# A change to a kernel

A Trainium2 kernel in raw Bass. Each change is traced through the code before it is run; then its result is given, and at the end why.

## The inputs

The reference program's inputs, by name, type and shape:

~~~text
L0_attn_a_x: float32 [8, 512, 256]
L0_attn_a_Wq: float32 [256, 1024]
L0_attn_a_Wk: float32 [256, 2048]
L0_attn_a_Wv: float32 [256, 2048]
L0_attn_a_Wb: float32 [256, 16]
L0_attn_a_Wa: float32 [256, 8]
L0_attn_a_A_log: float32 [8]
L0_attn_a_dt_bias: float32 [8]
L0_attn_a_conv_q_w: float32 [1024, 1, 4]
L0_attn_a_conv_k_w: float32 [2048, 1, 4]
L0_attn_a_conv_v_w: float32 [2048, 1, 4]
L0_attn_a_Wg: float32 [256, 1024]
L0_attn_a_norm_w: float32 [128]
L0_attn_a_Wo: float32 [1024, 256]
L0_attn_b_Wq: float32 [256, 2048]
L0_attn_b_Wk: float32 [256, 512]
L0_attn_b_Wv: float32 [256, 512]
L0_attn_b_Wg: float32 [2048, 4]
L0_attn_b_Wd: float32 [512, 4]
L0_attn_b_Wo: float32 [2048, 256]
L0_ffn_W1: float32 [512, 256]
L0_ffn_b1: float32 [512]
L0_ffn_W2: float32 [512, 512]
L0_ffn_b2: float32 [512]
L0_ffn_W3: float32 [256, 512]
L0_ffn_b3: float32 [256]
~~~

## The kernel

This version passes the check below. Parts that the changes do not touch are left out, as marked.

~~~python
from contextlib import ExitStack
import numpy as np
import concourse.bass as bass
from concourse import mybir
ACT = mybir.ActivationFunctionType
ALU = mybir.AluOpType
F32 = mybir.dt.float32
F32R = mybir.dt.float32r
AX_X = mybir.AxisListType.X
P = 128
B, L, D = 8, 512, 256
KD = D // P
TT = L // P
H = 8
NJ = 2
C = 64
NC = L // C
# ... lines 18 to 23 left out
HKV, G = 4, 4
# ... lines 25 to 37 left out
def constants():
# ... lines 39 to 54 left out
    for i, l in enumerate(LEVELS):
        s = 1 << l
        for n in range(C):
            pair = n // s
            lev[pair * 2 * s:pair * 2 * s + s, i, n] = -1.0
# ... lines 60 to 69 left out
class Chain:
    def __init__(self, eng, sem):
        self.eng, self.sem, self.n, self.base = eng, sem, 0, 0
    def link(self, ins):
        self.n += 1
        ins.then_inc(self.sem, 1)
        self.eng.wait_ge(self.sem, self.base + self.n)
# ... lines 77 to 80 left out
    def turn(self, base, n=0):
        self.base, self.n = base, n
def build_tables(nc, io, sems):
    BH = B * H
    with ExitStack() as ctx:
# ... lines 86 to 128 left out
        def _(sp):
# ... lines 130 to 146 left out
            def turn(b, par, more):
                sp.wait_ge(s["t_xT"], b + 1)
                if more:
                    load_x(b + 2, par)
                sp.wait_ge(s["t_xlo"], b + 2)
                store_rows(b, par)
                store_head(b, par)
                if more or par == 0:
                    load_head(b + 2, par)
# ... lines 156 to 158 left out
            with sp.Fori(0, B // 2 - 1) as pair:
                for par in (0, 1):
                    turn(pair * 2 + par, par, True)
# ... lines 162 to 177 left out
        def _(pool):
# ... lines 179 to 182 left out
            def split_head(h, pair, par):
                pool.wait_ge(s[f"t_wh{par}"], 16 * pair + 16)
                pool.wait_ge(s[f"t_ws{par}"], 32 * pair + 1)
# ... lines 186 to 189 left out
            with pool.Fori(0, H // 2) as pair:
                for par in (0, 1):
                    split_head(pair * 2 + par, pair, par)
            split_head(H, H // 2, 0)
        @block.tensor
        def _(pe):
            pe.wait_ge(s["t_const"], 48)
            with pe.Fori(0, B // 2) as pair:
                for par in (0, 1):
                    b = pair * 2 + par
# ... lines 200 to 222 left out
        def _(act):
# ... lines 224 to 226 left out
            with act.Fori(0, B // 2) as pair:
                for par in (0, 1):
                    b = pair * 2 + par
# ... lines 230 to 233 left out
                    act.wait_ge(s[f"t_out{par}"], 32 * pair + 1)
# ... lines 235 to 249 left out
        def _(dve):
            ch = Chain(dve, s["t_dve"])
            PER = 2 * TT
# ... lines 253 to 255 left out
            with dve.Fori(0, B // 2) as pair:
                for par in (0, 1):
                    b = pair * 2 + par
                    ch.turn(b * PER)
                    dve.wait_ge(s[f"t_x{par}"], 16 * pair + 16)
# ... lines 261 to 274 left out
                    assert PER == ch.n
                    dve.wait_ge(s["t_xhi"], b + 1)
                    V.tensor_tensor(x_lo[par][:], ps_x[:], x_hi[par][:], ALU.subtract).then_inc(s["t_xlo"], 1)
            ch.turn(B * PER)
# ... lines 279 to 305 left out
K0, K1, V0, V1, QB, GB = range(6)
NB = 6
def delta_rule(nc, io, sems):
    with ExitStack() as ctx:
# ... lines 310 to 315 left out
        HC = NC // 2
        QN = 4
# ... lines 318 to 327 left out
        kT = some(QN, "g_kT", [P, L, NJ])
        vT = sb("g_vT", [P, L, NJ])
        qT = sb("g_qT", [P, L])
# ... lines 331 to 349 left out
        S = some(2, "g_S", [P, P])
        R = sb("g_R", [P, P])
# ... lines 352 to 361 left out
        lev = [ps(f"g_lev{i}", [P, HC, P]) for i in (0, 1)]
# ... lines 363 to 366 left out
        UNITS = B * H
        BANK = {K0: r[0], K1: r[1], V0: r[2], QB: r[3], V1: r[2], GB: r[3]}
        TURN = {K0: 0, K1: 1, V0: 2, QB: 3, V1: 4, GB: 5}
        ktr_b, vtr_b, gram_b = (r[0], r[1]), (r[2], r[3]), lev
        kq_b, qtr_b = r[0], r[1]
        dm_b, dmt_b, gam_b = r[3], r[2], r[3]
        def by_chunk(bank, n=P):
            return bank[:].rearrange("p (c n) -> p c n", n=n)
        def half(m, hf):
            return m[:, hf * HC:(hf + 1) * HC, :]
# ... lines 377 to 394 left out
        START = {"d_proj": 1, "d_conv": 1, "d_silu": 2, "d_gate": 2, "d_store": 1, "d_kend": 2, "d_qg": 1, "d_at": 1, "d_on": 1,
                 "d_oT": 1, "d_U": 1, "d_L": 2, "d_bv": 2, "d_qsq": 1, "d_o": 2, "d_TU": 1, "d_zero": 1}
# ... lines 397 to 405 left out
        def _(sp):
# ... lines 407 to 415 left out
            def tables(u, par):
                sp.dma_start(tab[par][:].rearrange("p k c -> p (k c)"), io["tab_d"][:, bass.ds(u, 1), :].rearrange("p a k -> p (a k)")).then_inc(s[f"d_tab{par}"], 16)
            def weights(h, par):
                for i, piece in enumerate((w_hi, w_lo)):
                    sp.dma_start(piece[par][:].rearrange("p k n c -> p (k n) c").bitcast(F32),
                                 io["ws_d"][bass.ds(h, 1), i:i + 1].rearrange("a i p n c -> p (a i n) c")).then_inc(s[f"d_w{par}"], 16)
                sp.dma_start(taps[par][:], io["taps"][bass.ds(h, 1)].rearrange("a p n t -> p (a n) t")).then_inc(s[f"d_w{par}"], 16)
            def turn(u, q, pair, b, hp):
                par = q % 2
                store(u)
                sp.wait_ge(s["d_bv"], 2 * u + 2)
                tables(u + 1, 1 - par)
                sp.wait_ge(s["d_proj"], NB * u + 1)
                sp.wait_ge(s["d_conv"], 5 * u + 1)
# ... lines 430 to 456 left out
            for u in (UNITS, UNITS + 1, UNITS + 2):
                store(u)
            sp.wait_ge(s["d_w0"], 48 * (UNITS // 2 + 1))
            sp.wait_ge(s["d_tab0"], 16 * (UNITS // 2 + 1))
            sp.wait_ge(s["d_x"], 32 * (B + 1))
            sp.wait_ge(s["d_store"], 16 * (UNITS + 3) + 1)
        @block.tensor
        def _(pe):
            M = nc.tensor
            ident = cc["ident"]
            def project(u, par, n, pieces=(0, 1)):
                terms = [(a[par], c, k) for k in range(KD) for a, c in ((w_hi, x_hi), (w_hi, x_lo), (w_lo, x_hi))]
                for i, (a, c, k) in enumerate(terms):
                    if k not in pieces:
                        continue
                    mm = M.matmul(BANK[n][:], a[:, k, n, :], c[:, k, :], start=(i == 0), stop=(i == len(terms) - 1))
                if KD - 1 in pieces:
                    mm.then_inc(s["d_proj"], 1)
            def transposes(bank, src, n, sem):
                dst = by_chunk(bank)
                for c in range(n):
                    mm = M.transpose(dst[:, c, :], src(c), ident)
                mm.then_inc(sem, 1)
            def lev_nu(u, o, li, hf, own):
                l = LEVELS[li]
                if li == 0:
                    pe.wait_ge(s["d_TU"], 32 * u + 1)
                    if own:
                        pe.wait_ge(s["d_L"], 2 * u + 3 + hf)
                else:
                    pe.wait_ge(s["d_Tc"], NT2 * u + 2 * (li - 1) + hf + 1)
                for c in range(HC):
                    src = U[o][:, hf * HC + c, :]
                    if li == NLV - 1 and c:
                        mm = M.matmul(lev[hf][0:C, c, :], Lm[o][C:P, hf * HC + c, 0:C], U[o][C:P, hf * HC + c, :], start=True, stop=True)
                        continue
                    mm = M.matmul(lev[hf][:, c, :], Lm[o][:, hf * HC + c, :], src, start=True, stop=True)
                mm.then_inc(s["d_nu"], 1)
            def lev_un(u, li, hf):
                pe.wait_ge(s["d_nus"], NL2 * u + 2 * li + hf + 1)
                for c in range(HC):
                    rows = C if li == NLV - 1 and c else P
                    mm = M.matmul(lev[hf][0:rows, c, :].rearrange("p (j n) -> p j n", j=2), T[0:rows, hf * HC + c, 0:rows],
                                  nu[0:rows, hf * HC + c, :].unsqueeze(1).to_broadcast([rows, 2, C]), start=True, stop=True)
                mm.then_inc(s["d_un"], 1)
            def lev_T(u, o, li, hf):
                pe.wait_ge(s["d_U"], NL2 * u + 1 + 2 * li + hf + 1)
                for c in range(HC):
                    rows = C if li == NLV - 2 and c else P
                    mm = M.transpose(lev[hf][0:rows, c, 0:rows], U[o][0:rows, hf * HC + c, 0:rows], ident[0:rows, 0:rows])
                mm.then_inc(s["d_T"], 1)
            def spread_end(u):
                pe.wait_ge(s["d_gm"], u + 1)
                M.matmul(dm_b[:], rep[:, 1, :], gsum[:, 1], start=True, stop=True).then_inc(s["d_dm"], 1)
            def spread_read(u):
                M.matmul(dmt_b[:], rep[:, 2, :], gsum[:, 0], start=True, stop=True).then_inc(s["d_dm"], 1)
            def spread_start(u):
                pe.wait_ge(s["d_exp"], 3 * u + 1)
                M.matmul(gam_b[:], rep[:, 0, :], gsum[:, 0], start=True, stop=True).then_inc(s["d_dm"], 1)
            def chain_ks(u, q, c):
                pe.wait_ge(s["d_S"], (NC - 1) * u + c)
                keys = kT[(q + 2) % QN][:].rearrange("p (c t) j -> p c (t j)", c=NC)
                M.matmul(chn[:, 0, :], keys[:, c, :], S[c % 2][:], start=True, stop=True).then_inc(s["d_ks"], 1)
            def chain_u(u, par, c):
                if c == 0:
                    pe.wait_ge(s["d_oT"], u + 1)
                    pe.wait_ge(s["d_U"], NL2 * u + 1)
                else:
                    pe.wait_ge(s["d_R"], (NC - 1) * u + c)
                M.matmul(chn[:, 1, :], U[par][:, c, :], bv[par][:, 0, :] if c == 0 else R[:], start=True, stop=True).then_inc(s["d_u"], 1)
            def chain_s(u, q, c, made):
                if c == 0:
                    pe.wait_ge(s["d_kend"], 2 * made - 1)
                    pe.wait_ge(s["d_qg"], made)
                    pe.wait_ge(s["d_at"], made)
                    pe.wait_ge(s["d_on"], u + 1)
                pe.wait_ge(s["d_us"], NC * u + c + 1)
                if c < NC - 1:
                    M.matmul(chn[:, 2, :], kend[(q + 2) % QN][:, c, :], us[:], start=True, stop=True).then_inc(s["d_ds"], 1)
                dst = ob[:, c // 2, :]
                mm = M.matmul(dst, at[q % 2][:, c, :], us[:], start=(c % 2 == 0), stop=False)
                if c:
                    mm = M.matmul(dst, qg[q % 2][:, c, :], S[c % 2][:], start=False, stop=(c % 2 == 1))
                if c == NC - 1:
                    mm.then_inc(s["d_o"], 1)
            def turn(u, q, pair, b, hp, own=True, inverse=True):
                par = q % 2
# ... lines 544 to 661 stand in the diff
                    pe.wait_ge(s[f"d_w{1 - par}"], 48 * (pair + par) + 48)
                    pe.wait_ge(s["d_at"], u + 2)
                    project(u + 1, 1 - par, K0)
                if inverse:
                    lev_un(u, 2, 0)
                    lev_un(u, 2, 1)
                pe.wait_ge(s["d_on"], u + 2)
                for m in range(TT):
                    mm = M.transpose(chn[:, m, :], on[:, m, :], ident)
                mm.then_inc(s["d_ot"], 1)
            pe.wait_ge(s["d_const"], 32)
            pe.wait_ge(s["d_zero"], 1)
            pe.wait_ge(s["d_rep"], 1)
# ... lines 675 to 680 stand in the diff
            project(0, 0, K0)
            units(pe, turn)
            turn(UNITS, 0, None, None, None, own=False)
            turn(UNITS + 1, 1, None, None, None, own=False, inverse=False)
        @block.scalar
        def _(act):
            A = nc.scalar.activation
            def silu(u, q, n):
                act.wait_ge(s["d_conv"], 5 * u + TURN[n] + 2)
                dst = {K0: kT[q][:, :, 0], K1: kT[q][:, :, 1], V0: vT[:, :, 0], V1: vT[:, :, 1], QB: qT[:]}[n]
                if n == K0:
                    act.wait_ge(s["d_o"], u + 1)
                A(dst, conv[TURN[n] % 2][:], ACT.Silu).then_inc(s["d_silu"], 1)
            def first_tap(u, par, n):
                act.wait_ge(s["d_silu"], 5 * u + TURN[n] + 1)
                act.wait_ge(s["d_proj"], NB * u + 1 + TURN[n] + 1)
                A(conv[TURN[n] % 2][:], BANK[n][:], ACT.Copy, scale=taps[par][:, n, CONV - 1:CONV]).then_inc(s["d_tap"], 1)
            def copy_u(u, c):
                act.wait_ge(s["d_u"], NC * u + c + 1)
                A(us[:], chn[:, 1, :], ACT.Copy).then_inc(s["d_us"], 1)
            def copy_T(u, li, hf):
                act.wait_ge(s["d_T"], NT2 * u + 2 * li + hf + 1)
                if li == NLV - 2:
                    A(half(T, hf)[0:C, :, 0:C], lev[hf][0:C, :, 0:C], ACT.Copy).then_inc(s["d_Tc"], 1)
                else:
                    A(blk(half(T, hf), LEVELS[li], 0), blk(lev[hf][:], LEVELS[li], 0), ACT.Copy).then_inc(s["d_Tc"], 1)
            def decay_end(u):
                act.wait_ge(s["d_dm"], 3 * u + 1)
                A(dm[:].rearrange("p c n -> p (c n)"), dm_b[:], ACT.Exp).then_inc(s["d_exp"], 1)
            def decay_read(u, par):
                act.wait_ge(s["d_dm"], 3 * u + 2)
                A(dmt[par][:].rearrange("p c n -> p (c n)"), dmt_b[:], ACT.Exp).then_inc(s["d_exp"], 1)
            def decay_start(u, par):
                act.wait_ge(s["d_dm"], 3 * u + 3)
                A(gam[par][:], gam_b[:], ACT.Exp).then_inc(s["d_exp"], 1)
            def squares(u, hf):
                act.wait_ge(s["d_ktr"], 2 * u + 1 + hf)
                for c in range(hf * HC, (hf + 1) * HC):
                    ins = A(sq[:, c, :], by_chunk(ktr_b[hf])[:, c - hf * HC, :], ACT.Square, accum_out=ss[:, c:c + 1])
# ... lines 720 to 749 stand in the diff
                copy_u(u, 5)
                if own:
# ... lines 752 to 761 stand in the diff
                    act.wait_ge(s["d_qg"], u + 1)
                    decay_start(u + 1, 1 - par)
                copy_u(u, 7)
                if own:
                    act.wait_ge(s["d_rk2"], u + 1)
                    A(rk[:], rk2[:], ACT.Sqrt).then_inc(s["d_rk"], 1)
                act.wait_ge(s["d_o"], u + 3)
                A(osq[:], ob[:], ACT.Square).then_inc(s["d_osq"], 1)
                if inverse:
                    copy_T(u, 1, 0)
                    copy_T(u, 1, 1)
                act.wait_ge(s["d_oden"], u + 1)
                A(osd[:], oden[:], ACT.Sqrt).then_inc(s["d_osd"], 1)
                if own:
                    act.wait_ge(s["d_qtr"], u + 1)
# ... lines 777 to 787 stand in the diff
        @block.vector
# ... lines 789 to 795 stand in the diff
                for k in range(first, last):
                    tap = taps[par][:, n, CONV - 1 - k:CONV - k]
                    if k == 1:
                        dve.wait_ge(s["d_tap"], 5 * u + TURN[n] + 1)
                    else:
                        dve.wait_ge(ch.sem, ch.base + conv_link[0])
                    ins = V.scalar_tensor_tensor(out=y[:, k:L], in0=x[:, 0:L - k], scalar=tap, in1=y[:, k:L], op0=ALU.mult, op1=ALU.add)
                    if k < CONV - 1:
                        conv_link[0] = ch.mark(ins)
                    else:
                        ins.then_inc(s["d_conv"], 1)
            conv_link = [0]
            def lev_mask(u, li, hf):
                l = LEVELS[li]
                dve.wait_ge(s["d_nu"], NL2 * u + 2 * li + hf + 1)
                mask = packed(levels[:, li, :].unsqueeze(1).to_broadcast([P, HC, C]), l)
                V.tensor_tensor(packed(half(nu, hf), l), blk(lev[hf][:], l, 1), mask, ALU.mult).then_inc(s["d_nus"], 1)
            def lev_add(u, o, li, hf):
                l = LEVELS[li]
                dst = blk(half(U[o], hf), l, 1)
                dve.wait_ge(s["d_un"], NL2 * u + 2 * li + hf + 1)
                rows = C if li == NLV - 1 else P
                V.tensor_tensor(dst[0:rows], dst[0:rows], packed(lev[hf][:, :, 0:C], l)[0:rows], ALU.add).then_inc(s["d_U"], 1)
            def chain_R(u, q, c):
                dve.wait_ge(s["d_ks"], (NC - 1) * u + c)
                V.scalar_tensor_tensor(out=R[:], in0=chn[:, 0, :], scalar=ctab[(q + 2) % QN][:, 0, c:c + 1], in1=bv[q % 2][:, c, :],
                                       op0=ALU.mult, op1=ALU.add).then_inc(s["d_R"], 1)
            def chain_S(u, q, c):
                dve.wait_ge(s["d_ds"], (NC - 1) * u + c + 1)
                if c == 0:
                    ins = V.tensor_copy(S[1][:], chn[:, 2, :])
                else:
                    ins = V.scalar_tensor_tensor(out=S[(c + 1) % 2][:], in0=S[c % 2][:], scalar=ctab[(q + 2) % QN][:, 1, c:c + 1], in1=chn[:, 2, :],
                                                 op0=ALU.mult, op1=ALU.add)
                ins.then_inc(s["d_S"], 1)
            def lower(u, par, hf):
                if hf == 0:
                    dve.wait_ge(s["d_dp"], 2 * u + 2)
                dve.wait_ge(s["d_gram"], 2 * u + 1 + hf)
                V.tensor_tensor(half(Lm[par], hf).rearrange("p c (t j) -> p c t j", j=NJ), gram_b[hf][:].rearrange("p c (t j) -> p c t j", j=NJ),
                                half(dm, hf).unsqueeze(3).to_broadcast([P, HC, C, NJ]), ALU.mult).then_inc(s["d_L"], 1)
            def end_keys(u, q, hf):
# ... lines 838 to 906 stand in the diff
                ch.link(V.tensor_reduce(oss[:], osq[:], AX_X, ALU.add))
                V.scalar_tensor_tensor(out=oden[:], in0=oss[:], scalar=1.0 / P, in1=qden[(q + 2) % QN][:], op0=ALU.mult, op1=ALU.add).then_inc(s["d_oden"], 1)
                if own:
                    dve.wait_ge(s["d_rk"], u + 1)
                    ch.link(V.tensor_tensor(bk[:], rk[:], tab[par][:, 0, :], ALU.mult))
                    for hf in (0, 1):
                        dve.wait_ge(s["d_vtr"], 2 * u + 1 + hf)
                        V.tensor_tensor(half(bv[par], hf), by_chunk(vtr_b[hf]), bk[:, hf * HC:(hf + 1) * HC].unsqueeze(2).to_broadcast([P, HC, P]),
                                        ALU.mult).then_inc(s["d_bv"], 1)
                dve.wait_ge(s["d_osd"], u + 1)
                ch.link(V.reciprocal(orec[:], osd[:]))
                V.tensor_tensor(on[:], ob[:], orec[:].unsqueeze(2).to_broadcast([P, TT, P]), ALU.mult).then_inc(s["d_on"], 1)
                if own:
                    dve.wait_ge(s["d_kq"], u + 1)
                    dve.wait_ge(s["d_dp"], 2 * u + 1)
                    V.tensor_tensor(own_half(at[par]), pairs(by_chunk(kq_b, C)), pairs(dmt[par][:]), ALU.mult).then_inc(s["d_at"], 1)
# ... lines 923 to 928 stand in the diff
                dve.wait_ge(s["d_ot"], u + 1)
                dve.wait_ge(s["d_store"], 16 * u + 17)
                V.scalar_tensor_tensor(out=oT[:], in0=chn[:].rearrange("p m n -> p (m n)"), scalar=norm_w[:], in1=gate[(q + 2) % QN][:],
                                       op0=ALU.mult, op1=ALU.mult).then_inc(s["d_oT"], 1)
                if own:
                    dve.wait_ge(s["d_qsq"], u + 2)
                    V.tensor_scalar(qden[q][:], ssq[:], NORM_GUARD, P * LN_EPS, ALU.max, ALU.mult)
                if own and PER != ch.n:
                    raise ValueError(f"links of one turn: {ch.n}")
            for t in (oT, *kT, *kend, *bv, *U):
                V.memset(t[:], 0.0)
            V.memset(scrap[:, 31:32], 0.0).then_inc(s["d_zero2"], 1)
# ... lines 941 to 949 stand in the diff
            ch = Chain(pool, s["d_sub"])
            STEPS = 2 * (SM - 2) + 2
            def sums(u, pair, par):
                pool.wait_ge(s[f"d_tab{par}"], 16 * pair + 16)
                g = tab[par][:, 4, :].unsqueeze(2).to_broadcast([P, NC, C])
                G.tensor_tensor(gsum[:, 0], g, cc["le"].unsqueeze(1).to_broadcast([P, NC, C]), ALU.mult)
                G.tensor_tensor(gsum[:, 1], g, cc["gt"].unsqueeze(1).to_broadcast([P, NC, C]), ALU.mult).then_inc(s["d_gm"], 1)
            def substitute(u):
                pool.wait_ge(s["d_D"], 16 * u + 16)
                for k in range(1, SM - 1):
                    shape = [NSM, SM - 1 - k, k]
                    rest = small[:, k + 1:SM, 0:k]
                    ch.link(G.tensor_tensor(prod[:, 0:SM - 1 - k, 0:k], small[:, k + 1:SM, k:k + 1].to_broadcast(shape),
                                            small[:, k:k + 1, 0:k].to_broadcast(shape), ALU.mult))
                    ch.link(G.tensor_tensor(rest, rest, prod[:, 0:SM - 1 - k, 0:k], ALU.subtract))
                block_of = lambda name: cc[name][0:NSM].rearrange("p (i j) -> p i j", j=SM)
                ch.link(G.tensor_tensor(prod[:], small[:], block_of("below"), ALU.mult))
                G.tensor_tensor(inv[:, 0], prod[:], block_of("unit"), ALU.add)
                G.tensor_tensor(inv[:, 1], prod[:].rearrange("p i j -> p j i"), block_of("unit"), ALU.add).then_inc(s["d_X"], 1)
            def turn(u, q, pair, b, hp):
                par = q % 2
                ch.turn(u * STEPS)
                bc = lambda a: a.unsqueeze(2).to_broadcast([P, NC, C])
                pool.wait_ge(s["d_exp"], 3 * u + 2)
                G.tensor_tensor(dmt[par][:], dmt[par][:], cc["reach"].unsqueeze(1).to_broadcast([P, NC, C]), ALU.mult).then_inc(s["d_dp"], 1)
                pool.wait_ge(s["d_exp"], 3 * u + 3)
                sums(u + 1, pair + par, 1 - par)
                pool.wait_ge(s["d_rk2"], u + 1)
                ch.link(G.tensor_tensor(bk2[:], tab[par][:, 0, :], rk2[:], ALU.mult))
                G.tensor_tensor(dm[:], dm[:], bc(bk2[:]), ALU.mult).then_inc(s["d_dp"], 1)
                G.tensor_tensor(ctab[q][:, 0, :], tab[par][:, 1, :], rk2[:], ALU.mult)
                G.tensor_tensor(ctab[q][:, 1, :], tab[par][:, 2, :], cc["ones"][:, 0:NC], ALU.mult)
                substitute(u)
                pool.wait_ge(s["d_silu"], 5 * u + 6)
                pool.wait_ge(s["d_o"], u + 3)
                span = lambda t: t[:].rearrange("p (i e n) -> p i e n", e=2, n=C)
                G.tensor_tensor(own_half(qg[par]), span(qT), span(gam[par]), ALU.mult).then_inc(s["d_qg"], 1)
                assert ch.n == STEPS
# ... lines 988 to 1001 left out
D_SEMS = ["d_const", "d_zero", "d_zero2", "d_x", "d_w0", "d_w1", "d_tab0", "d_tab1", "d_store", "d_blank", "d_Ls", "d_D", "d_X", "d_XT", "d_TU", "d_sub",
          "d_proj", "d_tap", "d_rep", "d_gm", "d_dm", "d_exp", "d_conv", "d_silu", "d_gate", "d_ktr", "d_ksq", "d_rk2", "d_rk",
          "d_qtr", "d_qsq", "d_vtr", "d_bv", "d_kq", "d_at", "d_gram", "d_L", "d_dp",
          "d_kend", "d_qg", "d_nu", "d_nus", "d_un", "d_U", "d_T", "d_Tc",
          "d_ks", "d_R", "d_u", "d_us", "d_ds", "d_S", "d_o", "d_osq", "d_oden", "d_osd", "d_on", "d_ot", "d_oT", "d_dve"]
def feed_forward(nc, io, sems, p, src, dst, delta_out):
    with ExitStack() as ctx:
# ... lines 1009 to 1079 left out
            def turn(b, par, first, more):
                if more == 2:
                    sp.wait_ge(s["xb"], b + 1)
                    sp.wait_ge(s["xn"], b + 1)
                    load(b + 2, par)
                    if delta_out:
                        sp.wait_ge(s["o_lo"], H * b + 2 * H)
                        load_heads(b + 2)
                if not first:
                    store(b - 1, 1 - par)
# ... lines 1090 to 1138 left out
            def turn(b, par, first, more):
                if first:
                    pe.wait_ge(s["w_lo"], READY["w1_in"])
                layer_one(b, first)
                if first:
                    pe.wait_ge(s["w_lo"], READY["w3_in"])
                else:
                    layer_three(b - 1)
                if more and delta_out:
                    project_out(b + 1, first)
                pe.wait_ge(s["h1_lo"], N1 * b + N1)
                for n in range(N2):
                    if more and n == N2 - 1:
                        turn_rows(b + 1)
                    layer_two(n)
# ... lines 1154 to 1161 left out
        def _(act):
# ... lines 1163 to 1208 left out
            def split(i):
                pair, raw, name = weights[i]
                act.wait_ge(s[name], 16)
                A(flat(pair[0]), raw[:, 0:pair[0].shape[1] * pair[0].shape[2]], ACT.Copy).then_inc(s["w_hi"], 1)
# ... lines 1213 to 1229 left out
        def _(dve):
            V = nc.vector
            ch = Chain(dve, s["dve"])
            ADD = 2 if delta_out else 0
            PER = TT + 1 + TT + ADD
            def norm(b, par):
                ch.turn(b * PER)
# ... lines 1237 to 1253 left out
                assert ch.n == PER
# ... lines 1255 to 1292 left out
            def split(i):
                pair, raw, _ = weights[i]
                dve.wait_ge(s["w_hi"], i + 1)
                V.tensor_tensor(flat(pair[1]), raw[:, 0:pair[0].shape[1] * pair[0].shape[2]], flat(pair[0]), ALU.subtract).then_inc(s["w_lo"], 1)
# ... lines 1297 to 1310 left out
        def _(pool):
            G = nc.gpsimd
# ... lines 1313 to 1319 left out
            def turn(b, par, first, more):
                if more:
                    keep(b + 1, 1 - par, first)
# ... lines 1323 to 1328 left out
def attention(nc, io, sems, src, dst):
    with ExitStack() as ctx:
# ... lines 1331 to 1340 left out
        NQ, NK = HKV * G, HKV
# ... lines 1342 to 1344 left out
        LAST = B * HKV - 1
# ... lines 1346 to 1359 left out
        kT, v = two("kT", [P, L]), two("v", [P, TT, NK * P])
        vt_hi, vt_lo = (sb(f"vt_{i}", [TAIL, NK * P], F32R) for i in ("hi", "lo"))
        qT, pr = two("qT", [P, L]), two("pr", [P, TT, L])
# ... lines 1363 to 1452 left out
        def _(pe):
# ... lines 1454 to 1484 left out
            def scores(t, g, tp_, fresh=False):
                j = G * t + g
                pe.wait_ge(s["qT"], j + 1)
                if g == 0:
                    pe.wait_ge(s["kT"], t + 1)
                for i in range(TT):
                    if not (fresh and i < 2):
                        pe.wait_ge(s["lg"], TT * j + i - 1)
                    M.matmul(sc[i % 2][:, 0:width(i)], qT[g % 2][:, i * P:(i + 1) * P], kT[tp_][:, 0:width(i)], start=True, stop=True).then_inc(s["sc"], 1)
# ... lines 1494 to 1532 left out
            def turn(b, bp, n, t, begin, more):
# ... lines 1534 to 1539 left out
                pe.wait_ge(s["qT"], G * t + 2)
# ... lines 1541 to 1565 left out
                if nxt:
# ... lines 1567 to 1569 left out
                    pe.wait_ge(s["qT"], G * t + 3)
                    key(t + 1, there, nb)
                scores(t, 2, here)
                if nxt:
                    pe.wait_ge(s["kT"], t + 2)
                else:
                    pe.wait_ge(s["qT"], G * t + 3)
# ... lines 1577 to 1593 left out
                if nxt:
                    pe.wait_ge(s["qT"], G * t + 4)
# ... lines 1596 to 1604 left out
                if nxt:
                    scores(t + 1, 0, there)
                    pe.wait_ge(s["qT"], G * t + 5)
# ... lines 1608 to 1635 left out
            pe.wait_ge(s["kT"], 1)
# ... lines 1637 to 1643 left out
            pe.wait_ge(s["qT"], 1)
# ... lines 1645 to 1647 left out
            values(LAST, HKV - 1, 3, 1)
            pe.wait_ge(s["wo1"], 8 * B * HKV)
            pe.wait_ge(s["xadd"], 2 * LAST)
            project_out(LAST, 1, 0)
            pe.wait_ge(s["xadd"], 2 * LAST + 1)
            project_out(LAST, 1, 1)
        @block.scalar
        def _(act):
# ... lines 1656 to 1674 left out
            def key(t, tp_):
                act.wait_ge(s["k"], t + 1)
                A(kT[tp_][:], pa[:], ACT.Copy).then_inc(s["kT"], 1)
# ... lines 1678 to 1741 left out
            head_out(LAST, 1, 3)
        @block.vector
        def _(dve):
# ... lines 1745 to 1747 left out
            PER, PRO = 3 * G, 7
# ... lines 1749 to 1794 left out
            def query(t, g):
                dve.wait_ge(s["q"], G * t + g + 1)
                V.tensor_copy(qT[g % 2][:], pa[:]).then_inc(s["qT"], 1)
# ... lines 1798 to 1816 left out
            def normalise(t, g):
                ch.turn(PER * t, 3 * g)
# ... lines 1819 to 1913 left out
            add_out(LAST, 1, 0)
            add_out(LAST, 1, 1)
# ... lines 1916 to 1928 left out
            def turn(b, bp, n, t, begin, more):
                nxt = more or n < HKV - 1
                nb = 1 - bp if n == HKV - 1 else bp
                if nxt:
                    if not begin:
                        pool.wait_ge(s["lg"], G * TT * t)
                    else:
                        pool.wait_ge(s["gd"], 1)
                    spread(1 - n % 2, (n + 1) % HKV, nb, 8 * b - 8 * bp + 16 if n < HKV - 1 else 8 * b + 8 * bp + 16)
            spread(0, 0, 0, 16)
            loop(pool, turn)
ATTN_SEMS = ["xl", "x0", "x1", "in", "w", "wv", "wo0", "wo1", "out0", "out1", "kept", "kb0", "kb1",
             "gd", "gd_hi", "gd_lo", "tr", "x_hi", "x_lo", "gt", "gc", "sig", "keep", "vp", "v", "vtp", "vt_hi", "vt_lo", "w_hi", "w_lo", "wv_hi", "wv_lo",
             "mv", "std", "xn", "k", "kT", "q", "qT", "sc", "lg", "ex", "nrm", "ptr", "pta", "ptv", "pv", "oT", "fl", "ftr", "frow",
# ... lines 1943 to 1950 left out
def build(nc, io):
    for names, stage in STAGES:
        with ExitStack() as ctx:
            sems = {n: ctx.enter_context(nc.semaphore(n)) for n in names}
            stage(nc, io, sems)
            if stage is not STAGES[-1][1]:
# ... lines 1957 to 2008 left out
~~~

## The check

Each version is built for the chip and then run in the instruction-level simulator with its race detector on. The run must end, and the outputs must be finite and agree with the reference within bounds. A version can fail by a data race, a semaphore race, a deadlock, NaN or inf, wrong values, a read of memory that it has not written, or a refusal by the build. The simulator fills memory that was never written with NaN and refuses most reads of bytes that still belong to an earlier tile. The race detector takes semaphore waits and drains, with what follows from them, as order. Queue order serves between TensorE's matmuls and transposes, except in the row-tile case below; on another engine it does not order a compute instruction's write after an earlier compute instruction's read, whatever the distance. It also counts as data races, when nothing orders them, two engines on one PSUM bank and 32-partition quadrant, reads included; two matmuls from different row tiles of one tiling mode into one bank and quadrant; and two Pool instructions in which different Q7 cores both read or both write the same 16 partitions, the cores being counted from each operand's start partition. A wait on an engine's compute instruction covers its earlier compute instructions. Most reads of SBUF or PSUM bytes last written under another tensor's name are refused, padding included.

## Change 1, to the kernel above

~~~diff
--- before.py
+++ after.py
@@ -544,118 +544,121 @@
                 o = 1 - par
                 made = u + 1 if inverse else u
                 keys = lambda x: x[:].rearrange("p (c t) j -> p c (t j)", c=NC)
-                chain_u(u, par, 0)
-                if own:
-                    pe.wait_ge(s["d_qsq"], u + 1)
-                    project(u, par, K1)
-                chain_s(u, q, 0, made)
-                if own:
-                    pe.wait_ge(s["d_bv"], 2 * u + 1)
-                    project(u, par, V0, (0,))
-                chain_ks(u, q, 1)
-                if own:
-                    project(u, par, V0, (1,))
-                chain_u(u, par, 1)
-                if own:
-                    pe.wait_ge(s["d_bv"], 2 * u + 2)
-                    project(u, par, QB, (0,))
-                chain_s(u, q, 1, made)
-                if own:
-                    project(u, par, QB, (1,))
-                chain_ks(u, q, 2)
-                if own:
-                    pe.wait_ge(s["d_silu"], 5 * u + 4)
-                    transposes(ktr_b[0], lambda c: keys(kT[q])[:, c, :], HC, s["d_ktr"])
-                chain_u(u, par, 2)
-                if own:
-                    transposes(ktr_b[1], lambda c: keys(kT[q])[:, HC + c, :], HC, s["d_ktr"])
                 def gram(hf):
                     for c in range(HC):
                         k = keys(kT[q])[:, hf * HC + c, :]
                         mm = M.matmul(gram_b[hf][:, c, :], k, k, start=True, stop=True)
                     mm.then_inc(s["d_gram"], 1)
-                chain_s(u, q, 2, made)
-                if own:
-                    gram(0)
-                chain_ks(u, q, 3)
-                if own:
-                    gram(1)
-                chain_u(u, par, 3)
-                if own:
-                    pe.wait_ge(s["d_conv"], 5 * u + 4)
-                    project(u, par, V1, (0,))
-                chain_s(u, q, 3, made)
-                if own:
-                    project(u, par, V1, (1,))
-                chain_ks(u, q, 4)
-                if own:
-                    pe.wait_ge(s["d_conv"], 5 * u + 5)
-                    project(u, par, GB, (0,))
-                chain_u(u, par, 4)
-                if own:
-                    project(u, par, GB, (1,))
-                chain_s(u, q, 4, made)
-                if inverse:
-                    lev_nu(u, o, 0, 0, own)
-                chain_ks(u, q, 5)
-                if inverse:
-                    lev_nu(u, o, 0, 1, own)
-                if own:
-                    pe.wait_ge(s["d_gate"], u + 3)
-                    spread_end(u + 1)
-                chain_u(u, par, 5)
-                if inverse:
-                    lev_un(u, 0, 0)
-                chain_s(u, q, 5, made)
-                if inverse:
-                    lev_un(u, 0, 1)
-                chain_ks(u, q, 6)
-                if inverse:
-                    lev_T(u, o, 0, 0)
-                    lev_T(u, o, 0, 1)
-                if own:
-                    pe.wait_ge(s["d_conv"], 5 * u + 6)
-                    spread_read(u + 1)
-                chain_u(u, par, 6)
-                if own:
-                    spread_start(u + 1)
                 def read_out(hf):
                     dst = by_chunk(kq_b, C)
                     for c in range(hf * HC, (hf + 1) * HC):
                         mm = M.matmul(dst[:, c, :], keys(kT[q])[:, c, :], qT[:, c * C:(c + 1) * C], start=True, stop=True)
                     return mm
-                if inverse:
-                    lev_nu(u, o, 1, 0, own)
-                chain_s(u, q, 6, made)
-                if inverse:
-                    lev_nu(u, o, 1, 1, own)
-                chain_ks(u, q, 7)
+                if own:
+                    pe.wait_ge(s["d_qsq"], u + 1)
+                    project(u, par, K1)
+                chain_u(u, par, 0)
+                if own:
+                    pe.wait_ge(s["d_bv"], 2 * u + 1)
+                    project(u, par, V0, (0,))
+                chain_s(u, q, 0, made)
+                if own:
+                    project(u, par, V0, (1,))
+                chain_ks(u, q, 1)
+                if own:
+                    pe.wait_ge(s["d_bv"], 2 * u + 2)
+                    project(u, par, QB, (0,))
+                chain_u(u, par, 1)
+                if own:
+                    project(u, par, QB, (1,))
+                chain_s(u, q, 1, made)
+                if own:
+                    pe.wait_ge(s["d_silu"], 5 * u + 4)
+                    transposes(ktr_b[0], lambda c: keys(kT[q])[:, c, :], HC, s["d_ktr"])
+                chain_ks(u, q, 2)
+                if own:
+                    transposes(ktr_b[1], lambda c: keys(kT[q])[:, HC + c, :], HC, s["d_ktr"])
+                chain_u(u, par, 2)
+                if own:
+                    gram(0)
+                chain_s(u, q, 2, made)
+                if own:
+                    gram(1)
+                chain_ks(u, q, 3)
+                if own:
+                    pe.wait_ge(s["d_conv"], 5 * u + 4)
+                    project(u, par, V1, (0,))
+                chain_u(u, par, 3)
+                if own:
+                    project(u, par, V1, (1,))
+                chain_s(u, q, 3, made)
+                if own:
+                    pe.wait_ge(s["d_conv"], 5 * u + 5)
+                    project(u, par, GB, (0,))
+                chain_ks(u, q, 4)
+                if own:
+                    project(u, par, GB, (1,))
+                chain_u(u, par, 4)
                 if own:
                     pe.wait_ge(s["d_silu"], 5 * u + 6)
                     pe.wait_ge(s["d_kend"], 2 * u + 3)
+                    pe.wait_ge(s["d_ksq"], 2 * u + 1)
                     read_out(0)
+                chain_s(u, q, 4, made)
+                if own:
+                    read_out(1).then_inc(s["d_kq"], 1)
+                chain_ks(u, q, 5)
+                if inverse:
+                    lev_nu(u, o, 0, 0, own)
+                chain_u(u, par, 5)
+                if inverse:
+                    lev_nu(u, o, 0, 1, own)
+                chain_s(u, q, 5, made)
+                if inverse:
+                    lev_un(u, 0, 0)
+                chain_ks(u, q, 6)
+                if inverse:
+                    lev_un(u, 0, 1)
+                if own:
+                    pe.wait_ge(s["d_gate"], u + 3)
+                    spread_end(u + 1)
+                chain_u(u, par, 6)
+                if own:
+                    pe.wait_ge(s["d_conv"], 5 * u + 6)
+                    spread_read(u + 1)
+                if inverse:
+                    lev_T(u, o, 0, 0)
+                chain_s(u, q, 6, made)
+                if inverse:
+                    lev_T(u, o, 0, 1)
+                if own:
+                    spread_start(u + 1)
+                if inverse:
+                    lev_nu(u, o, 1, 0, own)
+                chain_ks(u, q, 7)
+                if inverse:
+                    lev_nu(u, o, 1, 1, own)
                 chain_u(u, par, 7)
                 if inverse:
                     lev_un(u, 1, 0)
                 chain_s(u, q, 7, made)
                 if inverse:
                     lev_un(u, 1, 1)
-                if own:
-                    read_out(1).then_inc(s["d_kq"], 1)
-                if inverse:
-                    lev_T(u, o, 1, 0)
-                    lev_T(u, o, 1, 1)
                 if own:
                     pe.wait_ge(s["d_silu"], 5 * u + 7)
                     pe.wait_ge(s["d_exp"], 3 * u + 6)
                     transposes(vtr_b[0], lambda c: keys(vT)[:, c, :], HC, s["d_vtr"])
+                if inverse:
+                    lev_T(u, o, 1, 0)
+                    lev_T(u, o, 1, 1)
+                if own:
                     transposes(vtr_b[1], lambda c: keys(vT)[:, HC + c, :], HC, s["d_vtr"])
+                    pe.wait_ge(s["d_kend"], 2 * u + 4)
+                    pe.wait_ge(s["d_ksq"], 2 * u + 2)
+                    transposes(qtr_b, lambda m: qT[:, m * P:(m + 1) * P], TT, s["d_qtr"])
                 if inverse:
                     lev_nu(u, o, 2, 0, own)
                     lev_nu(u, o, 2, 1, own)
-                if own:
-                    pe.wait_ge(s["d_kend"], 2 * u + 4)
-                    transposes(qtr_b, lambda m: qT[:, m * P:(m + 1) * P], TT, s["d_qtr"])
                 if own:
                     if hp * QN + q == H - 1:
                         pe.wait_ge(s["d_x"], 32 * b + 64)
@@ -675,6 +678,7 @@
             spread_end(0)
             spread_read(0)
             spread_start(0)
+            pe.wait_ge(s["d_exp"], 3)
             pe.wait_ge(s["d_x"], 32)
             pe.wait_ge(s["d_w0"], 48)
             pe.wait_ge(s["d_at"], 1)
@@ -720,30 +724,26 @@
                 ins.then_inc(s["d_ksq"], 1)
             def turn(u, q, pair=None, b=None, hp=None, own=True, inverse=True):
                 par = q % 2
-                if own:
-                    act.wait_ge(s[f"d_w{par}"], 48 * pair + 48)
-                    first_tap(u, par, K0)
                 copy_u(u, 0)
                 if own:
                     first_tap(u, par, K1)
-                copy_u(u, 1)
-                if own:
                     silu(u, q, K0)
                     first_tap(u, par, V0)
+                copy_u(u, 1)
                 if own:
                     silu(u, q, K1)
-                copy_u(u, 2)
-                if own:
                     first_tap(u, par, QB)
                     squares(u, 0)
+                copy_u(u, 2)
+                if own:
                     squares(u, 1)
+                    silu(u, q, V0)
                 copy_u(u, 3)
                 if own:
-                    silu(u, q, V0)
+                    silu(u, q, QB)
                     first_tap(u, par, V1)
                 copy_u(u, 4)
                 if own:
-                    silu(u, q, QB)
                     act.wait_ge(s["d_proj"], NB * u + 1 + NB)
                     act.wait_ge(s["d_oT"], u + 1)
                     A(gate[q][:], BANK[GB][:], ACT.Silu).then_inc(s["d_gate"], 1)
@@ -752,10 +752,9 @@
                     silu(u, q, V1)
                     act.wait_ge(s["d_L"], 2 * u + 4)
                     decay_end(u + 1)
+                copy_u(u, 6)
                 if inverse:
                     copy_T(u, 0, 0)
-                copy_u(u, 6)
-                if inverse:
                     copy_T(u, 0, 1)
                 if own:
                     decay_read(u + 1, 1 - par)
@@ -777,11 +776,15 @@
                     for m in range(TT):
                         ins = A(sqq[:, m, :], by_chunk(qtr_b)[:, m, :], ACT.Square, accum_out=ssq[:, m:m + 1])
                     ins.then_inc(s["d_qsq"], 1)
+                    act.wait_ge(s[f"d_w{1 - par}"], 48 * (pair + par) + 48)
+                    first_tap(u + 1, 1 - par, K0)
                     A(tiny[:], tiny[:], ACT.Silu)
             act.wait_ge(s["d_zero"], 1)
             decay_end(0)
             decay_read(0, 0)
             decay_start(0, 0)
+            act.wait_ge(s["d_w0"], 48)
+            first_tap(0, 0, K0)
             units(act, turn)
             turn(UNITS, 0, own=False)
             turn(UNITS + 1, 1, own=False, inverse=False)
@@ -789,7 +792,7 @@
         def _(dve):
             V = nc.vector
             ch = Chain(dve, s["d_dve"])
-            PER = 14
+            PER, PRE = 14, 1
             LAST = 2
             def convolve(u, par, n, first, last):
                 y, x = conv[TURN[n] % 2], BANK[n]
@@ -838,69 +841,68 @@
                 V.tensor_tensor(half(kend[q], hf), by_chunk(ktr_b[hf]), tab[q % 2][:, 3, hf * HC:(hf + 1) * HC].unsqueeze(2).to_broadcast([P, HC, P]),
                                 ALU.mult).then_inc(s["d_kend"], 1)
             def turn(u, q, pair=None, b=None, hp=None, own=True, inverse=True, base=None):
-                ch.turn(u * PER if base is None else base)
+                ch.turn(u * PER + PRE if base is None else base)
+                conv_link[0] = 0
                 par = q % 2
                 o = 1 - par
                 if own:
-                    dve.wait_ge(s[f"d_w{par}"], 48 * pair + 48)
-                    convolve(u, par, K0, 1, 2)
+                    convolve(u, par, K0, 2, 4)
+                    convolve(u, par, K1, 1, 2)
                 chain_S(u, q, 0)
                 if own:
-                    convolve(u, par, K0, 2, 4)
+                    convolve(u, par, K1, 2, 3)
                 chain_R(u, q, 1)
                 if own:
-                    convolve(u, par, K1, 1, 3)
+                    convolve(u, par, K1, 3, 4)
+                    convolve(u, par, V0, 1, 2)
                 chain_S(u, q, 1)
                 if own:
-                    convolve(u, par, K1, 3, 4)
+                    convolve(u, par, V0, 2, 3)
                 chain_R(u, q, 2)
                 if own:
-                    convolve(u, par, V0, 1, 3)
+                    convolve(u, par, V0, 3, 4)
+                    convolve(u, par, QB, 1, 2)
                 chain_S(u, q, 2)
                 if own:
-                    convolve(u, par, V0, 3, 4)
-                chain_R(u, q, 3)
-                if own:
-                    convolve(u, par, QB, 1, 3)
+                    convolve(u, par, QB, 2, 3)
                     dve.wait_ge(s["d_ksq"], 2 * u + 2)
                     ch.link(V.tensor_scalar(ss[:], ss[:], NORM_GUARD, None, ALU.max))
                     V.reciprocal(rk2[:], ss[:]).then_inc(s["d_rk2"], 1)
+                chain_R(u, q, 3)
+                if own:
+                    convolve(u, par, QB, 3, 4)
+                    dve.wait_ge(s[f"d_tab{par}"], 16 * pair + 16)
+                    end_keys(u, q, 0)
                 chain_S(u, q, 3)
                 if own:
-                    convolve(u, par, QB, 3, 4)
+                    end_keys(u, q, 1)
                 chain_R(u, q, 4)
-                if own:
-                    convolve(u, par, V1, 1, 2)
-                chain_S(u, q, 4)
                 if own:
                     lower(u, par, 0)
                     lower(u, par, 1)
+                chain_S(u, q, 4)
+                if own:
+                    convolve(u, par, V1, 1, 2)
                 chain_R(u, q, 5)
                 if own:
                     convolve(u, par, V1, 2, 3)
                 if inverse:
                     lev_mask(u, 0, 0)
+                chain_S(u, q, 5)
+                if inverse:
                     lev_mask(u, 0, 1)
-                chain_S(u, q, 5)
-                if inverse:
-                    lev_add(u, o, 0, 0)
                 if own:
                     convolve(u, par, V1, 3, 4)
                 chain_R(u, q, 6)
                 if inverse:
+                    lev_add(u, o, 0, 0)
                     lev_add(u, o, 0, 1)
-                if own:
-                    dve.wait_ge(s[f"d_tab{par}"], 16 * pair + 16)
-                    end_keys(u, q, 0)
                 chain_S(u, q, 6)
                 if inverse:
                     lev_mask(u, 1, 0)
                 chain_R(u, q, 7)
                 if inverse:
                     lev_mask(u, 1, 1)
-                if own:
-                    end_keys(u, q, 1)
-                if inverse:
                     lev_add(u, o, 1, 0)
                     lev_add(u, o, 1, 1)
                 dve.wait_ge(s["d_osq"], u + 1)
@@ -923,6 +925,9 @@
                 if inverse:
                     lev_mask(u, 2, 0)
                     lev_mask(u, 2, 1)
+                if own:
+                    dve.wait_ge(s[f"d_w{1 - par}"], 48 * (pair + par) + 48)
+                    convolve(u + 1, 1 - par, K0, 1, 2)
                 if inverse:
                     lev_add(u, o, 2, 0)
                     lev_add(u, o, 2, 1)
@@ -941,9 +946,12 @@
             dve.wait_ge(s["d_zero"], 1)
             dve.wait_ge(s["d_const"], 32)
             V.tensor_copy(rep[:], const[:, CONSTS["ones"][0]:CONSTS["gt_rep"][1]].rearrange("p (n k) -> p n k", n=3)).then_inc(s["d_rep"], 1)
+            ch.turn(0)
+            dve.wait_ge(s["d_w0"], 48)
+            convolve(0, 0, K0, 1, 2)
             units(dve, turn)
             turn(UNITS, 0, own=False)
-            turn(UNITS + 1, 1, own=False, inverse=False, base=UNITS * PER + LAST)
+            turn(UNITS + 1, 1, own=False, inverse=False, base=UNITS * PER + PRE + LAST)
         @block.gpsimd
         def _(pool):
             G = nc.gpsimd
~~~

### Trace

1. Hunks, in order.
 - PE `turn`: K1 projection moves ahead of `chain_u(…, 0)`. V0, QB, ktr, gram, V1 and GB shift by one chain slot. `read_out` moves from slots 6-7 to slot 4, with an added `d_ksq` wait. The level work of li 0 starts after `chain_ks(5)`. vtr and qtr regroup, with a `d_ksq` wait before qtr. Banks r0-r3, lev0, lev1.
 - PE prologue: `d_exp >= 3` is added.
 - ACT: `first_tap(u+1, K0)` moves to the end of turn u, with a prologue copy for unit 0. The silu and squares calls shift.
 - DVE: `PRE = 1` in the chain base and `conv_link[0] = 0` at turn start. The K0 tap k=1 of unit u+1 runs at the end of turn u. `rk2`, `end_keys` and `lower` move earlier; lev masks and adds shift. The prologue convolves K0 once.

2. DVE link count. Each convolution marks k=1 and k=2. A turn holds K0 k=2 (1), K1, V0, QB, V1 (8), the next K0 k=1 (1), and links for `ss`, `oss`, `bk`, `orec` (4). That is 14 = PER, so the `raise` stays silent. The prologue makes d_dve 1 = PRE. Turn 0 has base 1, and K0 k=2 waits for 1+0. At turn u, K0 k=2 waits for 14u+1, which is exactly the last mark of turn u-1, since no link follows that mark. Turn 64 has base 897 and two links, and the last turn has base 64*14+1+2. The counts agree. Resetting `conv_link` loses nothing, because the base already includes the carried mark.

3. Is conv[0] overwritten too early? V1 (TURN 4) and the next K0 (TURN 0) both use conv[0]. `first_tap(u+1, K0)` waits for d_silu 5u+6. With START 2, that is only QB's silu; V1's gives 5u+7. ACT queue order does not cover a write after a read. It also waits for d_proj 6(u+1)+2, however. PE issues that projection after `pe.wait_ge(s["d_silu"], 5 * u + 7)` before vtr, so V1's silu has completed. For the other taps, K1 waits for 5u+2 (past QB of u-1), V0 for 5u+3 (K0), QB for 5u+4 (K1), V1 for 5u+5 (V0). Each covers its buffer.

4. Weights and taps. The removed waits on `d_w{par}` at turn start are replaced one turn earlier by `48 * (pair + par) + 48` on `d_w{1 - par}`. For u=0 this is d_w1 >= 48, for u=1 d_w0 >= 96, for u=63 d_w0 >= 48*33. SP's own final wait expects that last total, so the load for unit 64 exists. A reload of the same parity follows SP's d_conv 5u+1 (V1 of the unit before), so taps still in use stay. The K1 to V1 readers follow the earlier wait.

5. r0 through a turn. K0(u+1) is written after d_at u+2, when `at` has read kq. ACT taps it, and DVE reads it only after d_tap. ktr0 waits for d_silu 5u+4, hence after K0's and K1's convolutions. Squares on ACT and `end_keys` on DVE read the same bank: do they collide? DVE waits for `d_ksq` 2u+2 before `rk2`, and `end_keys` follows that. `read_out(0)` waits for d_kend 2u+3 and d_ksq 2u+1, which are both readers of ktr0. `at` waits for d_kq. This bank is ordered.

6. r1: K1 waits for d_qsq u+1 (sqq of u-1 done). ktr1 follows K1's silu. qtr waits for d_kend 2u+4 and d_ksq 2u+2. `first_tap(u+1)` reads r0, not r1.

7. r2 and r3. V0 waits for d_bv 2u+1 and QB for 2u+2, so the vtr reads are over. The exp reads of dmt and gam ended under turn u-1's d_exp 3u+3, and for unit 0 under the new `d_exp >= 3`. V1 waits for d_conv 5u+4 (V0 done) and GB for 5u+5 (QB done). `spread_end` waits for d_gate u+3 and `spread_read` for d_conv 5u+6. `spread_start` waits for d_exp 3u+4, and vtr for 3u+6. All readers are covered.

8. lev banks. Gram comes after `chain_u(0)`'s d_U wait, when all adds of u-1 are done. lev_nu(0, hf) waits for d_L 2u+3+hf. lev_un follows d_nus, lev_T follows d_U, and lev_nu(1) follows d_Tc, so PE and readers alternate per bank. The 64-row tile of lev_nu(2) is separated from lev_T's tile by d_Tc, and from lev_un by d_nus.

9. Buffers written earlier. `rk2` at turn u: Pool's `ctab` of u-1 read it. `chain_s(0)` waits for d_qg `made` = u+1, which is qg(u-1) and later than that ctab, and DVE follows through d_ds. qT (silu QB) and vT (silu V0) move up. Their old readers, qg and PE's `read_out` and transposes, precede d_u of slots 1 to 3, which ACT has waited on. kend[q] last served turn u-2. `end_keys` has the d_tab wait before it. dm is rewritten for unit u+1 only after d_L 2u+4.

10. Deadlock, slots 0-4. ACT copies u(0) and taps K1; DVE does K0, K1 k=1 and S(0). V0's second half follows chain_s(0), then tap V0, with R(1) independent of it. PE's wait for silu K1 needs K1 k=3, right after R(1). squares(0) precedes copy_u(2) and needs only ktr0, issued before chain_ks(2). squares(1) follows copy_u(2), and ktr1 precedes chain_u(2). `lower` waits for d_dp 2u+2, whose Pool side needs rk2, d_exp 3u+3 and the next table; SP loads that table after d_bv 2u+2. `read_out` needs silu QB, which ACT runs before copy_u(4), after QB k=3 on DVE.

11. Slots 5-7. mask(0,0) before S(5) needs lev_nu after chain_ks(5). mask(0,1) needs the one before chain_s(5). V1 k=3 precedes R(6), so `spread_read`'s d_conv is met. lev_add(0,·) needs both lev_un, issued before chain_u(6). copy_T(0,1) needs lev_T issued after chain_s(6), whose us(6) ACT copied first. lev_nu(1,·) then proceeds, and decay_start's spread_start precedes it.

12. Turn end. DVE: at, mask 2, then K0 k=1 waiting for d_tap. ACT's tap waits for PE's K0 projection, which waits for d_at, already behind DVE. PE issued lev_nu(2) before that projection and lev_un(2) after it, and DVE's lev_add(2) comes after the tap. There is no cycle. In the prologue, DVE makes d_rep before its convolution and ACT ends the decays first, so PE's d_exp 3 is reached.

13. SP's middle lines and the START increments are left out; the printed waits keep the order of all increments on d_proj, d_conv, d_silu and d_tap.

14. No fault was found. The riskiest new access is ACT's early write of conv[0] for unit u+1, which PE's d_silu 5u+7 wait, carried by d_proj, closes. The forecast is a pass, with residual risk in the unseen SP lines.

Verdict before the run: it passes the check (chance of passing: 86 in 100).

### Result

The version passed the check. It also gave the right result on a Trainium2 chip.

## Why change 1 passed

A near version failed with a data race:

~~~text
PsumBankConflict: PSUM bank conflict (core 0): PE WRITE(g_r2) and the earlier Activation READ(g_r2) both use PSUM bank 4, partitions 0-31, and nothing orders them: the earlier instruction is Activation instruction #42 and engine PE is only synchronized with Activation instructions through #41.
Prior Instruction I-7374 : ACT Activation wait:S[d_dm]>=2 out=[dt.float32@g_dmt0_set:[[512, 128], [1, 512]]] in=[dt.float32@g_r2_set:[[512, 128], [1, 512]], 0, 1, 0] func=ActivationFunctionType.Exp  update:S[d_exp]++1
[cut]
~~~

From that version to this one:

~~~diff
--- before.py
+++ after.py
@@ -679,4 +679,5 @@
             spread_read(0)
             spread_start(0)
+            pe.wait_ge(s["d_exp"], 3)
             pe.wait_ge(s["d_x"], 32)
             pe.wait_ge(s["d_w0"], 48)
~~~

The place most easily broken is the first write of bank `r[2]` in unit 0. `dmt_b` is `r[2]`, and `decay_read(0, 0)` on ACT reads it, waiting for `d_dm` 2 and raising `d_exp`. That is the message's instruction #42. V0's projection writes the same bank. It used to follow `chain_s(u, q, 0, made)`, whose `d_us` wait needs `copy_u(0)`, an ACT compute instruction after all three decays; by the stated check, a wait on an engine's compute instruction covers its earlier compute instructions. The change moves `project(u, par, V0, (0,))` ahead of `chain_s`. Every wait left before it in turn 0 is met by initial values: `d_qsq`, `d_oT`, `d_U` by 1 and `d_bv` by 2; so is the prologue's `d_at`. The prologue's other waits, apart from `spread_start`'s on `d_exp`, are not on ACT instructions. PE then knows only `spread_start`'s `d_exp` 1, that is `decay_end(0)`, hence "only synchronized with Activation instructions through #41".

The near version lacks only `pe.wait_ge(s["d_exp"], 3)`. The printed part of the message does not name the PE instruction, but by the code it is this first half of V0: every other write of `r[2]` after the prologue follows `chain_s(u, q, 0, made)` of unit 0, whose `d_us` wait covers the read. With the line, PE waits for all three reads. In later turns `d_exp` 3u+6 before vtr does this. The rule, two engines on one bank and quadrant, comes from the message and the Trainium skill's PSUM page.

The trace in hindsight. The forecast was right. Step 7 decided it: "for unit 0 under the new `d_exp >= 3`" is exactly the line that the near version lacks. Step 14 ranked the `conv[0]` write as riskiest; the near run shows the unit 0 write of `r[2]` as the one that broke.

One false detail: step 1, "`read_out` moves from slots 6-7 to slot 4". Both old calls stood in slot 7, after `chain_ks(u, q, 7)` and after `chain_s(u, q, 7, made)`.

The link counts in step 2 recount to 14, with base 897 for turn 64, though `mark` itself is left out. Steps 4 and 13 rested on left-out SP lines; the pass settles those for the simulator, and a chip run also gave the right result.

To carry over. When a PSUM write moves ahead of a cross-engine wait, list which earlier reads of that bank the wait covered by implication, and test the first trip separately, where semaphores with starting values satisfy the remaining waits at once.
